# A change to a kernel

A Trainium2 kernel in raw Bass. Each change is traced through the code before it is run; then its result is given, and at the end why.

## The inputs

From the reference program:

~~~python
kernel_name = 'mk_adj_preln_d2_adj_r2_9b021c'
_drawn_inputs = setup_inputs
def setup_inputs(seed: int=0):
    np.random.seed(seed)
    _w = jnp.asarray
    def _rec_inputs():
        import jax
        import jax.numpy as jnp
        _gk = jax.random.key(seed)
        x = -0.0005207 + 1.001 * jax.random.normal(jax.random.fold_in(_gk, 1), (8192, 128), jnp.float32)
        _a = jax.random.bernoulli(jax.random.fold_in(_gk, 2), 0.00195312, (8192, 8192))
        _a = jnp.logical_or(_a, jnp.swapaxes(_a, -1, -2))
        _a = jnp.logical_or(_a, jnp.eye(8192, dtype=bool))
        adj = _a.astype(jnp.int32)
        return (x, adj)
    x, adj = _rec_inputs()
    def _L0_gnn_setup():
        import jax, jax.numpy as jnp
        import numpy as np
        N = 4096
        F_IN = 128
        F_OUT = 128
        ALPHA = 0.2
        NEG_BIG = -9000000000000000.0
        key = jax.random.key(seed)
        k1, k2, k3, k4 = jax.random.split(key, 4)
        h = jax.random.normal(k1, (N, F_IN), dtype=jnp.float32)
        adj = jax.random.randint(k2, (N, N), 0, 2, dtype=jnp.int32)
        W = jax.random.normal(k3, (F_IN, F_OUT), dtype=jnp.float32) * (1.414 / np.sqrt(F_IN))
        a = jax.random.normal(k4, (2 * F_OUT, 1), dtype=jnp.float32) * (1.414 / np.sqrt(2 * F_OUT))
        return {'h': h, 'adj': adj, 'W': W, 'a': a}
    _L0_gnn_all = _L0_gnn_setup()
    _L0_gnn_in = {k: v for k, v in _L0_gnn_all.items() if k in ('W', 'a')}
    del _L0_gnn_all
    def _L1_gnn_setup():
        import jax, jax.numpy as jnp
        import numpy as np
        N, D, H = (4096, 128, 128)
        KEEP_RATIO = 0.5
        TEMP = 1.0
        COS_EPS = 0.0001
        NEG = -9000000000000000.0
        def _cos_normalize(x):
            n = jnp.linalg.norm(x, axis=-1, keepdims=True)
            return x / jnp.maximum(n, COS_EPS)
        key = jax.random.key(seed)
        k1, k2, k3, k4 = jax.random.split(key, 4)
        features = jax.random.normal(k1, (N, D), dtype=jnp.float32)
        adj = jax.random.randint(k2, (N, N), 0, 2, dtype=jnp.int32)
        Wq = jax.random.normal(k3, (H, D), dtype=jnp.float32) * 0.001
        Wk = jax.random.normal(k4, (H, D), dtype=jnp.float32) * 0.001
        return {'features': features, 'adj': adj, 'Wq': Wq, 'Wk': Wk}
    _L1_gnn_all = _L1_gnn_setup()
    _L1_gnn_in = {k: v for k, v in _L1_gnn_all.items() if k in ('Wq', 'Wk')}
    del _L1_gnn_all
    return {'x': x, 'adj': adj, 'L0_gnn_W': _L0_gnn_in['W'], 'L0_gnn_a': _L0_gnn_in['a'], 'L1_gnn_Wq': _L1_gnn_in['Wq'], 'L1_gnn_Wk': _L1_gnn_in['Wk']}
def setup_inputs(seed=0):
    import zlib
    import numpy as np
    out = dict(_drawn_inputs(seed))
    spreads = {}
    factors = {}
    for name, (base, spread) in spreads.items():
        noise = np.random.default_rng([zlib.crc32(name.encode()), seed]).standard_normal(out[name].shape)
        drawn = base * np.exp(spread * noise) if base else spread * noise
        out[name] = jnp.asarray(drawn.astype(out[name].dtype))
    for name, factor in factors.items():
        out[name] = (out[name] * factor).astype(out[name].dtype)
    return out
~~~

## The kernel

This version passes the check below. Parts that the changes do not touch are left out, as marked.

~~~python
import numpy as np
import concourse.bass as bass
from concourse import mybir
from contextlib import ExitStack
F32, F16, I32 = mybir.dt.float32, mybir.dt.float16, mybir.dt.int32
ALU = mybir.AluOpType
ACT = mybir.ActivationFunctionType
AX = mybir.AxisListType
N, D, P = 8192, 128, 128
T = N // P
IW = 512
NI = N // IW
NJ = T // 2
STEP = 2048
RING = 4
LAG = 3
C0 = 1024
NC0 = N // C0
IT0 = C0 // P
G0 = T // (STEP // C0) // RING
IT1 = IW // P
SPREAD = 6
G1 = T // (STEP // IW) // RING
VW = D + 2
UW = 2 * D + 2
EPS = 1e-5
ALPHA = 0.2
LIFT = 30.0
EMPTY = 1e-36
COS_EPS = 1e-4
UNIT = 64.0
TINY = 1e-30
LN = ("diff", "total", "m2", "dsq", "between", "var", "rstd", "nbias")
EPI0 = ("den", "neg", "elu", "x1", "stats") + LN + ("hi", "lo")
EPI1 = ("some", "max", "recip", "scale", "keep", "kept", "y")
def graph_layers(nc, x, adj, w, wt, a, wqk, out):
    ctx = ExitStack()
    with ctx:
        def sb(name, shape, dt=F32):
            return ctx.enter_context(nc.sbuf_tensor(name, shape, dt))
        def sem(name):
            return ctx.enter_context(nc.semaphore(name))
        a_rows = nc.dram_tensor("a_rows", [T, P], F32, kind="Internal").ap()
        x1_dram = nc.dram_tensor("x1_dram", [P, N], F32, kind="Internal").ap()
        h_dram = nc.dram_tensor("h_dram", [P, N], F32, kind="Internal").ap()
        ident = sb("ident", [P, P])
# ... lines 47 to 54 left out
        ab_col = sb("ab_col", [P, 2, T])
        ab_max = sb("ab_max", [P, 2])
        ab_top = sb("ab_top", [P, 2])
        shift = sb("shift", [P, 6])
# ... lines 59 to 64 left out
        p_ring = sb("p_ring", [P, RING, STEP])
        r_ring = sb("r_ring", [P, 2, C0])
        v_buf = sb("v_buf", [P, T * VW])
        q_buf = sb("q_buf", [P, 2, N], F16)
        u_buf = sb("u_buf", [P, T, UW], F16)
        hl_buf = sb("hl_buf", [P, 2, RING, STEP], F16)
        v0 = v_buf[:, :].rearrange("p (t c) -> p t c", c=VW)
        k_buf = v_buf[:, 0:N].bitcast(F16).rearrange("p (s n) -> p s n", s=2)
        xs = q_buf[:, :, :].rearrange("p s n -> p (s n)").bitcast(F32)
        scratch = hl_buf[:, :, :, :].rearrange("p s r n -> p (s r n)").bitcast(F32)
        z_buf = scratch[:, 0:C0]
        e_buf = scratch[:, C0:2 * C0]
        h_buf = scratch[:, 2 * C0:3 * C0]
        flat = p_ring[:, :, :].rearrange("p r n -> p (r n)")
        h_ring = flat[:, 0:2 * IW].rearrange("p (r n) -> p r n", r=2)
        ht_ring = flat[:, 2 * IW:4 * IW].rearrange("p (r n) -> p r n", r=2)
        sq_buf = flat[:, 4 * IW:6 * IW]
        qk_ring = flat[:, 6 * IW:10 * IW].rearrange("p (r n) -> p r n", r=2)
        w_ext = flat[:, 10 * IW:10 * IW + VW]
        wt_sb = flat[:, 11 * IW:11 * IW + P]
        at_sb = flat[0:T, 12 * IW:12 * IW + P]
        stats1 = flat[:, 13 * IW:13 * IW + 6 * T].rearrange("p (t s) -> p t s", s=6)
        e_x1 = r_ring[:, 0, 0:IW]
        e_h = r_ring[:, 0, IW:2 * IW]
        e_t = r_ring[:, 1, 0:IW]
        e_y = r_ring[:, 1, IW:2 * IW]
        bank = ctx.enter_context(nc.psum_tensor("bank", [P, 8, 512], F32))
        s_w = sem("weights_in")
        s_x = [sem(f"x_in{i}") for i in range(4)]
# ... lines 94 to 97 left out
        s_stats = sem("ln1_statistics")
# ... lines 99 to 101 left out
        s_h1t = sem("h1t_ready")
# ... lines 103 to 105 left out
        s_ab = sem("ab_step")
        s_top = sem("ab_top_ready")
        s_exp0 = sem("factors_ready")
        s_at = sem("a_transposed")
        s_atc = sem("a_rows_copied")
        s_aw = sem("a_rows_written")
        s_rin = [sem("r_in0"), sem("r_in1")]
        s_r = sem("r_ready")
# ... lines 114 to 117 left out
        s_even = sem("even_tile_ready")
        s_p = sem("weights_ready")
        s_used = sem("weights_used")
        s_acc = sem("layer0_sums_ready")
        s_free = sem("layer0_sums_read")
# ... lines 123 to 125 left out
        s_hw = sem("h_written")
        s_hm = [sem("h_in0"), sem("h_in1")]
        s_ht = sem("ht_ready")
        s_htc = sem("ht_copied")
        s_qk = sem("qk_ready")
        s_sq = sem("squares_ready")
        s_n2 = sem("norm_step")
# ... lines 133 to 135 left out
        s_hi = sem("qk_high")
        s_lo = sem("qk_low")
# ... lines 138 to 149 left out
        def acc0(par, it):
            b, k = 3 * par + it // 3, it % 3
            return bank[:, b, k * (D + 1):(k + 1) * (D + 1)]
        def acc0_group(par, b):
            n = min(3, IT0 - 3 * b)
            return bank[:, 3 * par + b, 0:n * (D + 1)].rearrange("p (n c) -> p n c", n=n)
        def acc1(par, it):
            return bank[:, 4 + 2 * par + it // 2, (it % 2) * (D + 1):(it % 2 + 1) * (D + 1)]
        def p0(k):
            return p_ring[:, k, :].rearrange("p (b j n) -> p b j n", b=2, j=2)
        def chunks0(eng, chunk):
            chunk(0, 0)
            with eng.Fori(0, (NC0 - 2) // 2) as pair:
                chunk(2 * pair + 1, 1)
                chunk(2 * pair + 2, 0)
            chunk(NC0 - 1, 1)
# ... lines 166 to 171 left out
        SN0 = NC0 * G0
        @block.sync
        def _(sp):
            for i in range(4):
                q = slice(i * N // 4, (i + 1) * N // 4)
                sp.dma_start(xs[:, q], x[:, q]).then_inc(s_x[i], 16)
            sp.dma_start(w_ext[:, 0:D], w).then_inc(s_w, 16)
            sp.dma_start(wt_sb[:, :], wt).then_inc(s_w, 16)
            sp.dma_start(a_sb[:, :], a).then_inc(s_w, 16)
            sp.dma_start(wqk_sb[:, :], wqk).then_inc(s_w, 16)
            adj_lanes = adj.rearrange("b j p n -> p b j n")
            def load0(c, j, k):
                sp.dma_start(adj_ring[:, k, :].rearrange("p (b j n) -> p b j n", b=2, j=1),
                             adj_lanes[:, bass.ds(2 * c, 2), bass.ds(j, 1), :]).then_inc(s_adj[k], 16)
            def load1(i, j, k):
                sp.dma_start(adj_ring[:, k, :].rearrange("p (b j n) -> p b j n", b=1, j=2),
                             adj_lanes[:, bass.ds(i, 1), bass.ds(2 * j, 2), :]).then_inc(s_adj[k], 16)
            for k in range(RING):
                load0(0, k, k)
            sp.wait_ge(s_atc, 1)
            sp.dma_start(a_rows[:, :], at_sb[:, :]).then_inc(s_aw, 16)
            sp.wait_ge(s_aw, 16)
            a_flat = a_rows.rearrange("t p -> (t p)")
            def load_r(c, par):
                row = a_flat[bass.ds(c * C0, C0)].rearrange("(o n) -> o n", o=1)
                sp.dma_start(r_ring[:, par, :], row.to_broadcast([P, C0])).then_inc(s_rin[par], 16)
            load_r(0, 0)
            def chunk(c, par):
                first = isinstance(c, int) and c == 0
                last = isinstance(c, int) and c == NC0 - 1
                def group(g):
                    for k in range(RING):
                        sp.wait_ge(s_p, RING * (G0 * c + g - 1) + k + 1)
                        load0(c, RING * g + k, k)
                if not first:
                    group(0)
                if not last:
                    if not first:
                        sp.wait_ge(s_p, RING * G0 * c)
                    load_r(c + 1, 1 - par)
                with sp.Fori(0, G0 - 1) as h:
                    group(h + 1)
            chunks0(sp, chunk)
            sp.wait_ge(s_hw, 16 * (NC0 - 1))
            def load_h(g, r):
                sp.dma_start(h_ring[:, r, :], h_dram[:, bass.ds(g * IW, IW)]).then_inc(s_hm[r], 16)
            sp.wait_ge(s_used, RING * SN0)
            load_h(0, 0)
            load_h(1, 1)
            for k in range(RING):
                load1(0, k, k)
            with sp.Fori(0, NI // 2 - 2) as gg:
                for r in range(2):
                    sp.wait_ge(s_ht, 2 * gg + r + 1)
                    load_h(2 * gg + r + 2, r)
            sp.wait_ge(s_hw, 16 * NC0)
            for r in range(2):
                sp.wait_ge(s_ht, NI - 3 + r)
                load_h(NI - 2 + r, r)
            def chunk1(i, par):
                first = isinstance(i, int) and i == 0
                def group(g):
                    for k in range(RING):
                        sp.wait_ge(s_m, RING * (G1 * i + g - 1) + k + 1)
                        load1(i, RING * g + k, k)
# ... lines 237 to 242 left out
        def _(pool):
            nc.gpsimd.memset(ident[:, :], 0.0).then_inc(s_ident, 1)
            pool.wait_ge(s_ident, 1)
            nc.gpsimd.affine_select(out=ident[:, :], in_=ident[:, :], compare_op=ALU.not_equal, fill=1.0,
                                    base=0, pattern=[[-1, P]], channel_multiplier=1).then_inc(s_ident, 1)
            nc.gpsimd.memset(empty_w[:, :], EMPTY).then_inc(s_const, 1)
            nc.gpsimd.memset(u_buf[:, :, D:D + 2], 1.0).then_inc(s_const, 1)
            pool.wait_ge(s_ab, 4)
            nc.gpsimd.partition_all_reduce(ab_top[:, :], ab_max[:, :], P, bass.bass_isa.ReduceOp.max).then_inc(s_top, 1)
        @block.scalar
        def _(act):
            act.wait_ge(s_wa, 1)
            nc.scalar.activation(w_ext[:, D:VW], bank[:, 7, 0:2], ACT.Copy).then_inc(s_wa_sb, 1)
            def norm1(g, r):
                act.nop(nofuse=True)
# ... lines 258 to 262 left out
            def evac1(g, r):
                act.wait_ge(s_wh, g + 1)
                act.nop(nofuse=True)
                for b in range(2):
                    src = bank[:, 2 + 2 * r + b, 0:2 * VW].rearrange("p (n c) -> p n c", n=2)
                    ins = nc.scalar.activation(v0[:, bass.ds(4 * g + 2 * b, 2), :], src, ACT.Copy)
                ins.then_inc(s_whc, 1)
            for q in range(4):
# ... lines 271 to 277 left out
                with act.Fori(2 * q, 2 * q + (1 if q == 0 else 2)) as h:
                    for r in range(2):
                        g = 2 * h + r if q == 0 else 2 * h + r - 2
                        act.wait_ge(s_h1t, g + 1)
                        norm1(g + 2, r)
                        evac1(g, r)
            evac1(T // 4 - 2, 0)
            evac1(T // 4 - 1, 1)
            act.wait_ge(s_at, 1)
            nc.scalar.activation(at_sb[:, :], bank[0:T, 6, 0:P], ACT.Copy).then_inc(s_atc, 1)
            act.wait_ge(s_ab, 12)
            nc.scalar.activation(f_col[:, :], ab_col[:, 1, :], ACT.Exp, bias=shift[:, 2:3]).then_inc(s_exp0, 1)
            nc.scalar.activation(s_col[:, :], ab_col[:, 1, :], ACT.Exp, bias=shift[:, 3:4], scale=ALPHA).then_inc(s_exp0, 1)
            act.wait_ge(s_exp0, 2)
            nc.scalar.activation(ns_col[:, :], s_col[:, :], ACT.Copy, scale=-1.0).then_inc(s_exp0, 1)
            act.wait_ge(s_exp0, 3)
            def row_factor(c, par):
                act.wait_ge(s_rin[par], 16 * ((c - par) // 2 + 1) if isinstance(c, int) else 8 * (c - par) + 16)
                nc.scalar.activation(r_ring[:, par, :], r_ring[:, par, :], ACT.Exp, bias=shift[:, 4:5],
                                     scale=1.0 - ALPHA).then_inc(s_r, 1)
            row_factor(0, 0)
            def epilogue(c, par):
                at = lambda step: len(EPI0) * c + EPI0.index(step) + 1
                def quotient():
                    act.wait_ge(s_ev, at("den"))
                    for it in range(IT0):
                        ins = nc.scalar.activation(z_buf[:, it * P:(it + 1) * P], acc0(par, it)[:, 0:D], ACT.Copy,
                                                   scale=den[:, 0, it:it + 1])
                    ins.then_inc(s_free, 1)
                def exponential():
                    act.wait_ge(s_ev, at("neg"))
                    nc.scalar.activation(e_buf, e_buf, ACT.Exp).then_inc(s_ea, 1)
                def root():
                    act.wait_ge(s_ev, at("x1"))
                    act.dma_start(x1_dram[:, bass.ds(c * C0, C0)], xs[:, bass.ds(c * C0, C0)]).then_inc(s_x1w, 16)
                    act.wait_ge(s_ev, at("var"))
                    nc.scalar.activation(small[:, 4, 0:IT0], small[:, 3, 0:IT0], ACT.Sqrt).then_inc(s_ea, 1)
                def normalised():
                    act.wait_ge(s_ev, at("nbias"))
                    if not (isinstance(c, int) and c == 0):
                        act.wait_ge(s_hw, 16 * c)
                    act.nop(nofuse=True)
                    for it in range(IT0):
                        ins = nc.scalar.activation(h_buf[:, it * P:(it + 1) * P], xs[:, bass.ds(c * C0 + it * P, P)],
                                                   ACT.Relu, bias=nbias[:, it:it + 1], scale=rstd[:, it:it + 1])
                    ins.then_inc(s_ea, 1)
                    act.wait_ge(s_ea, 3 * c + 3)
                    act.dma_start(h_dram[:, bass.ds(c * C0, C0)], h_buf).then_inc(s_hw, 16)
                return quotient, exponential, root, normalised
            def chunk(c, par):
                first = isinstance(c, int) and c == 0
                last = isinstance(c, int) and c == NC0 - 1
                parts = {} if first else {(g + 1, 1): part for g, part in enumerate(epilogue(c - 1, 1 - par))}
                if not last:
                    parts[SPREAD - 1, 1] = lambda: row_factor(c + 1, 1 - par)
                def group(g, peeled=False):
                    for k in range(RING):
                        n = RING * (G0 * c + g) + k
                        j = 2 * (RING * g + k) + 1
                        if not (first and peeled):
                            act.wait_ge(s_used, n - RING + 1)
                            act.nop(nofuse=True)
                        dst = p0(k)[:, :, 1, :]
                        row = r_ring[:, par, :].rearrange("p (b n) -> p b n", b=2)
                        nc.scalar.activation(dst, row, ACT.Relu, bias=ns_col[:, bass.ds(j, 1)],
                                             scale=f_col[:, bass.ds(j, 1)]).then_inc(s_half, 1)
                        act.wait_ge(s_half, n + 1)
                        act.nop(nofuse=True)
                        nc.scalar.activation(dst, dst, ACT.Identity, bias=s_col[:, bass.ds(j, 1)]).then_inc(s_odd, 1)
                        if isinstance(g, int) and (g, k) in parts:
                            parts[g, k]()
                if first:
                    act.wait_ge(s_r, 1)
                else:
                    act.wait_ge(s_r, c + 1)
                for g in range(SPREAD):
                    group(g, peeled=(g == 0))
                with act.Fori(0, G0 - SPREAD) as h:
                    group(h + SPREAD)
            chunks0(act, chunk)
            quotient, exponential, ln_root, normalised = epilogue(NC0 - 1, 1)
            quotient()
            act.wait_ge(s_x1w, 16 * (NC0 - 1))
            def copy_ht(g, r):
                act.wait_ge(s_ht, g + 1)
                nc.scalar.activation(ht_ring[:, r, :], bank[:, r, :], ACT.Copy).then_inc(s_htc, 1)
            def square(g, r):
                act.wait_ge(s_qk, g + 1)
                nc.scalar.activation(sq_buf, bank[:, 2 + 2 * r:4 + 2 * r, :].rearrange("p b n -> p (b n)"),
                                     ACT.Square).then_inc(s_sq, 1)
            def high(g):
                act.wait_ge(s_qt, g + 1)
                act.nop(nofuse=True)
                nc.scalar.activation(q_buf[:, 0, bass.ds(g * IW, IW)], bank[:, 6, :], ACT.Copy).then_inc(s_hi, 1)
                nc.scalar.activation(k_buf[:, 0, bass.ds(g * IW, IW)], bank[:, 7, :], ACT.Copy).then_inc(s_hi, 1)
            def root(g):
                act.wait_ge(s_n2, 3 * g + 1)
                nc.scalar.activation(norm[:, 1, :], norm[:, 0, :], ACT.Sqrt).then_inc(s_nr, 1)
            def block_of(g, r):
                copy_ht(g + 1, r)
                act.wait_ge(s_n2, 3 * (g - 1) + 1)
                square(g, 1 - r)
                root(g)
                high(g - 1)
            copy_ht(0, 0)
            copy_ht(1, 1)
            exponential()
            square(0, 0)
            root(0)
            block_of(1, 0)
            ln_root()
            block_of(2, 1)
            normalised()
            block_of(3, 0)
            block_of(4, 1)
            act.wait_ge(s_x1w, 16 * NC0)
            with act.Fori(0, NI // 2 - 3) as gg:
                for r in range(2):
                    block_of(2 * gg + r + 5, r)
            act.wait_ge(s_n2, 3 * (NI - 2) + 1)
            square(NI - 1, 1)
            root(NI - 1)
            high(NI - 2)
            high(NI - 1)
            def exps(n, k):
                for hf in range(2):
                    act.wait_ge(s_s, 2 * n + hf + 1)
                    nc.scalar.activation(p_ring[:, k, hf * 1024:(hf + 1) * 1024],
                                         bank[:, 2 * hf:2 * hf + 2, :].rearrange("p b n -> p (b n)"), ACT.Exp,
                                         scale=1.0 / (UNIT * UNIT)).then_inc(s_e, 1)
            def high_part(n, k):
                act.wait_ge(s_m, n + 1)
# ... lines 410 to 412 left out
                def quotient():
                    act.wait_ge(s_fv, at("scale"))
                    for it in range(IT1):
                        ins = nc.scalar.activation(e_t[:, it * P:(it + 1) * P], acc1(par, it)[:, 0:D], ACT.Copy,
                                                   scale=den[:, 3, it:it + 1])
                    ins.then_inc(s_ofree, 1)
# ... lines 419 to 446 left out
        def _(dve):
            V = nc.vector
# ... lines 449 to 461 left out
            def scale_bias(lo, hi, at, done):
                V.reciprocal(rstd[:, lo:hi], small[:, 4, lo:hi]).then_inc(done, 1)
                dve.wait_ge(done, at("rstd"))
                V.scalar_tensor_tensor(nbias[:, lo:hi], small[:, 1, lo:hi], -0.5, rstd[:, lo:hi],
                                       ALU.mult, ALU.mult).then_inc(done, 1)
            def copy_h1t(g, r, start=False):
                dve.wait_ge(s_h1t, g + 1)
                if not start:
                    dve.wait_ge(s_wh, g - 1)
                V.tensor_copy(ht_ring[:, r, :], bank[:, r, :]).then_inc(s_h1c, 1)
            ln_at = lambda q: (lambda step: len(LN) * q + LN.index(step) + 1)
            def statistics(q):
                dve.wait_ge(s_x[q], 16)
                with dve.Fori(4 * q, 4 * q + 4) as g:
                    for k in range(4):
                        t = 4 * g + k
                        ins = V.bn_stats(stats1[:, bass.ds(t, 1), :].rearrange("p o s -> p (o s)"),
                                         xs[:, bass.ds(t * P, P)])
                    ins.then_inc(s_stats, 1)
                dve.wait_ge(s_stats, 4 * (q + 1))
                variance(stats1, 16 * q, 16 * q + 16, ln_at(q), s_stat)
            for q in range(4):
                statistics(q)
                dve.wait_ge(s_sd, q + 1)
                scale_bias(16 * q, 16 * q + 16, ln_at(q), s_stat)
                if q:
                    with dve.Fori(0, 2) as h:
                        for r in range(2):
                            copy_h1t(4 * q - 2 + 2 * h + r, r)
                else:
                    copy_h1t(0, 0, True)
                    copy_h1t(1, 1, True)
            copy_h1t(T // 4 - 2, 0)
            copy_h1t(T // 4 - 1, 1)
            dve.wait_ge(s_whc, T // 4)
            V.tensor_copy(ab_col[:, 0, :], v0[:, :, D]).then_inc(s_ab, 1)
            V.tensor_copy(ab_col[:, 1, :], v0[:, :, D + 1]).then_inc(s_ab, 1)
            dve.wait_ge(s_ab, 2)
            V.reduce_max(ab_max[:, 0:1], ab_col[:, 0, :], AX.X).then_inc(s_ab, 1)
            V.reduce_max(ab_max[:, 1:2], ab_col[:, 1, :], AX.X).then_inc(s_ab, 1)
            V.memset(v0[:, :, D], 1.0).then_inc(s_ab, 1)
            dve.wait_ge(s_top, 1)
            top_a, top_b = ab_top[:, 0:1], ab_top[:, 1:2]
            V.tensor_tensor(shift[:, 0:1], top_a, top_b, ALU.add).then_inc(s_ab, 1)
            V.tensor_scalar(shift[:, 2:3], top_b, -1.0, LIFT, ALU.mult, ALU.add).then_inc(s_ab, 1)
            V.tensor_scalar(shift[:, 3:4], top_b, -ALPHA, 2 * LIFT, ALU.mult, ALU.add).then_inc(s_ab, 1)
            V.tensor_scalar(shift[:, 4:5], top_b, 1.0 - ALPHA, LIFT, ALU.mult, ALU.add).then_inc(s_ab, 1)
            dve.wait_ge(s_ab, 9)
            V.tensor_scalar(shift[:, 1:2], shift[:, 0:1], 1.0 - ALPHA, 0.0, ALU.mult, ALU.max).then_inc(s_ab, 1)
            dve.wait_ge(s_ab, 10)
            V.tensor_tensor(shift[:, 3:4], shift[:, 3:4], shift[:, 1:2], ALU.subtract).then_inc(s_ab, 1)
# ... lines 513 to 555 left out
                def group(g, peeled=False):
                    for k in range(RING):
                        turn = G0 * c + g
                        n = RING * turn + k
                        j = 2 * (RING * g + k)
                        if not (first and peeled):
                            dve.wait_ge(s_used, n - RING + 1)
                        row = r_ring[:, par, :].rearrange("p (b n) -> p b n", b=2)
                        V.tensor_scalar(p0(k)[:, :, 0, :], row, f_col[:, bass.ds(j, 1)], s_col[:, bass.ds(j, 1)],
                                        ALU.mult, ALU.max).then_inc(s_even, 1)
                        dve.wait_ge(s_even, n + 1)
                        dve.wait_ge(s_odd, n + 1)
                        dve.wait_ge(s_adj[k], 16 * (turn + 1))
                        V.scalar_tensor_tensor(p_ring[:, k, :], adj_ring[:, k, :], 0.0, p_ring[:, k, :],
                                               ALU.is_gt, ALU.mult).then_inc(s_p, 1)
                        if isinstance(g, int) and (g, k) in parts:
                            parts[g, k]()
# ... lines 573 to 580 left out
            denominators, negative, residual, scales, split = epilogue(NC0 - 1, 1)
            denominators()
            negative()
            def norms(g, r):
                dve.wait_ge(s_sq, g + 1)
                V.reduce_sum(norm[:, 0, :], sq_buf.rearrange("p (v f) -> p v f", f=D), AX.X).then_inc(s_n2, 1)
            def scaled(g, r, start=False):
                dve.wait_ge(s_nr, g + 1)
                if not start:
                    dve.wait_ge(s_qt, g - 1)
                V.tensor_scalar(norm[:, 2, :], norm[:, 1, :], COS_EPS, 1.0 / UNIT, ALU.max, ALU.mult).then_inc(s_n2, 1)
                dve.wait_ge(s_n2, 3 * g + 2)
                V.reciprocal(norm[:, 3, :], norm[:, 2, :]).then_inc(s_n2, 1)
                dve.wait_ge(s_n2, 3 * g + 3)
                src = bank[:, 2 + 2 * r:4 + 2 * r, :].rearrange("p b n -> p (b n)").rearrange("p (v f) -> p v f", f=D)
                V.tensor_tensor(qk_ring[:, r, :].rearrange("p (v f) -> p v f", f=D), src,
                                norm[:, 3, :].unsqueeze(2).to_broadcast([P, 8, D]), ALU.mult).then_inc(s_qn, 1)
            def low(g):
                for i, buf in enumerate((q_buf, k_buf)):
                    dve.wait_ge(s_hi, 2 * g + i + 1)
                    at = bass.ds(g * IW, IW)
                    V.tensor_tensor(buf[:, 1, at], bank[:, 6 + i, :], buf[:, 0, at], ALU.subtract).then_inc(s_lo, 1)
            def block_of(g, r, start=False):
                norms(g, 1 - r)
                scaled(g, 1 - r, start)
                low(g - 1)
            norms(0, 0)
            scaled(0, 0, True)
            residual()
            block_of(1, 0, True)
            scales()
            block_of(2, 1)
            split()
            block_of(3, 0)
            block_of(4, 1)
            with dve.Fori(0, NI // 2 - 3) as gg:
                for r in range(2):
                    block_of(2 * gg + r + 5, r)
            norms(NI - 1, 1)
            scaled(NI - 1, 1)
            low(NI - 2)
            low(NI - 1)
            def mask(n, k, turn):
                dve.wait_ge(s_e, 2 * n + 2)
                dve.wait_ge(s_adj[k], 16 * (SN0 + turn + 1))
                V.scalar_tensor_tensor(p_ring[:, k, :], adj_ring[:, k, :], 0.0, p_ring[:, k, :],
                                       ALU.is_gt, ALU.mult).then_inc(s_m, 1)
# ... lines 628 to 680 left out
        def _(pe):
            mm = nc.tensor.matmul
            pe.wait_ge(s_w, 64)
            mm(bank[:, 7, 0:2], wt_sb[:, :], a_sb[:, :], start=True, stop=True).then_inc(s_wa, 1)
            pe.wait_ge(s_ident, 2)
            def transpose(src, r, done):
                for k in range(4):
                    f = slice(k * P, (k + 1) * P)
                    ins = nc.tensor.transpose(bank[:, r, f], src[:, r, f], ident[:, :])
                ins.then_inc(done, 1)
            def t1(g, r, start=False):
                pe.wait_ge(s_h1, g + 1)
                if not start:
                    pe.wait_ge(s_h1c, g - 1)
                transpose(h_ring, r, s_h1t)
            def project(g, r, start=False):
                pe.wait_ge(s_h1c, g + 1)
                if not start:
                    pe.wait_ge(s_whc, g - 1)
                for k in range(4):
                    ins = mm(bank[:, 2 + 2 * r + k // 2, (k % 2) * VW:(k % 2 + 1) * VW],
                             ht_ring[:, r, k * P:(k + 1) * P], w_ext[:, :], start=True, stop=True)
                ins.then_inc(s_wh, 1)
# ... lines 704 to 713 left out
                    t1(2 * gg + r + 4, r)
            project(T // 4 - 2, 0)
            project(T // 4 - 1, 1)
            pe.wait_ge(s_ab, 1)
            nc.tensor.transpose(bank[0:T, 6, 0:P], ab_col[:, 0, :], ident[:, :]).then_inc(s_at, 1)
            pe.wait_ge(s_whc, T // 4)
            pe.wait_ge(s_const, 2)
            def chunk(c, par):
                first = isinstance(c, int) and c == 0
                def group(g, peeled=False):
                    for k in range(RING):
                        pe.wait_ge(s_p, RING * (G0 * c + g) + k + 1)
                        for jj in range(2):
                            j = 2 * (RING * g + k) + jj
                            for it in range(IT0):
                                start = peeled and k == 0 and jj == 0 and it % 3 == 0
                                f = slice((it % 4) * P, (it % 4 + 1) * P)
                                ins = mm(acc0(par, it), p0(k)[:, it // 4, jj, f], v_buf[:, bass.ds(j * VW, D + 1)],
                                         start=start, stop=False, skip_group_check=True)
                        ins.then_inc(s_used, 1)
                group(0, peeled=True)
                with pe.Fori(0, G0 - 1) as h:
                    group(h + 1)
                if first:
                    pe.wait_ge(s_vsum, 1)
                for it in range(IT0):
                    ins = mm(acc0(par, it), empty_w[:, :], v_sum[:, :], start=False, stop=True, skip_group_check=True)
                ins.then_inc(s_acc, 1)
            chunks0(pe, chunk)
            def t2(g, r, start=False):
                pe.wait_ge(s_hm[r], 8 * (g - r) + 16)
                if not start:
                    pe.wait_ge(s_htc, g - 1)
                transpose(h_ring, r, s_ht)
            def qk(g, r, start=False):
                pe.wait_ge(s_htc, g + 1)
                if not start:
                    pe.wait_ge(s_qn, g - 1)
                for k in range(4):
                    ins = mm(bank[:, 2 + 2 * r + k // 2, (k % 2) * 2 * D:(k % 2 + 1) * 2 * D],
                             ht_ring[:, r, k * P:(k + 1) * P], wqk_sb[:, :], start=True, stop=True)
                ins.then_inc(s_qk, 1)
            def t3(g, r, start=False):
                pe.wait_ge(s_qn, g + 1)
                if not start:
                    pe.wait_ge(s_lo, 2 * g)
                for k in range(4):
                    for i in range(2):
                        v = (2 * k + i) * D
                        ins = nc.tensor.transpose(bank[:, 6 + i, k * P:(k + 1) * P], qk_ring[:, r, v:v + D], ident[:, :])
                ins.then_inc(s_qt, 1)
            t2(0, 0, True)
            t2(1, 1, True)
            pe.wait_ge(s_free, NC0)
            qk(0, 0, True)
            t2(2, 0)
            qk(1, 1, True)
            t3(0, 0, True)
            t2(3, 1)
            qk(2, 0)
            t3(1, 1)
            with pe.Fori(0, NI // 2 - 2) as gg:
                for r in range(2):
                    g = 2 * gg + r + 3
                    t2(g + 1, r)
                    qk(g, 1 - r)
                    t3(g - 1, r)
            qk(NI - 1, 1)
            t3(NI - 2, 0)
            t3(NI - 1, 1)
            parts = ((0, 0), (0, 1), (1, 0))
            def scores(i, g, k, start):
                n = RING * (G1 * i + g) + k
                for hf in range(2):
                    if not start:
                        pe.wait_ge(s_e, 2 * (n - 1) + hf + 1)
                    for m in range(2):
                        j = 4 * (RING * g + k) + 2 * hf + m
# ... lines 792 to 826 left out
def kernel(x, adj, L0_gnn_W, L0_gnn_a, L1_gnn_Wq, L1_gnn_Wk):
# ... lines 828 to 841 left out
    args = [nc.dram_tensor(n, v.shape, mybir.dt.from_np(v.dtype), kind="ExternalInput").ap() for n, v in arrays.items()]
    args.append(nc.dram_tensor("out", (P, N), F32, kind="ExternalOutput").ap())
# ... lines 844 to 848 left out
~~~

## The check

Each version is built for the chip and then run in the instruction-level simulator with its race detector on. The run must end, and the outputs must be finite and agree with the reference within bounds. A version can fail by a data race, a semaphore race, a deadlock, NaN or inf, wrong values, a read of memory that it has not written, or a refusal by the build. The simulator fills memory that was never written with NaN and refuses most reads of bytes that still belong to an earlier tile.

## Change 1, to the kernel above

~~~diff
--- before.py
+++ after.py
@@ -76,14 +76,14 @@
         e_buf = scratch[:, C0:2 * C0]
         h_buf = scratch[:, 2 * C0:3 * C0]
         flat = p_ring[:, :, :].rearrange("p r n -> p (r n)")
-        h_ring = flat[:, 0:2 * IW].rearrange("p (r n) -> p r n", r=2)
-        ht_ring = flat[:, 2 * IW:4 * IW].rearrange("p (r n) -> p r n", r=2)
-        sq_buf = flat[:, 4 * IW:6 * IW]
-        qk_ring = flat[:, 6 * IW:10 * IW].rearrange("p (r n) -> p r n", r=2)
-        w_ext = flat[:, 10 * IW:10 * IW + VW]
-        wt_sb = flat[:, 11 * IW:11 * IW + P]
-        at_sb = flat[0:T, 12 * IW:12 * IW + P]
-        stats1 = flat[:, 13 * IW:13 * IW + 6 * T].rearrange("p (t s) -> p t s", s=6)
+        h_ring = scratch[:, 6 * IW:8 * IW].rearrange("p (r n) -> p r n", r=2)
+        ht_ring = scratch[:, 8 * IW:10 * IW].rearrange("p (r n) -> p r n", r=2)
+        sq_buf = scratch[:, 10 * IW:12 * IW]
+        qk_ring = scratch[:, 12 * IW:16 * IW].rearrange("p (r n) -> p r n", r=2)
+        w_ext = flat[:, 0:VW]
+        wt_sb = flat[:, IW:IW + P]
+        at_sb = scratch[0:T, 15 * IW:15 * IW + P]
+        stats1 = flat[:, 3 * IW:3 * IW + 6 * T].rearrange("p (t s) -> p t s", s=6)
         e_x1 = r_ring[:, 0, 0:IW]
         e_h = r_ring[:, 0, IW:2 * IW]
         e_t = r_ring[:, 1, 0:IW]
@@ -106,6 +106,7 @@
         s_ab = sem("ab_step")
         s_top = sem("ab_top_ready")
         s_exp0 = sem("factors_ready")
+        s_ab0 = sem("a_broadcast")
         s_at = sem("a_transposed")
         s_atc = sem("a_rows_copied")
         s_aw = sem("a_rows_written")
@@ -153,6 +154,12 @@
         def acc0_group(par, b):
             n = min(3, IT0 - 3 * b)
             return bank[:, 3 * par + b, 0:n * (D + 1)].rearrange("p (n c) -> p n c", n=n)
+        def ht_bank(r):
+            return bank[:, 6 + r, :]
+        def qk_banks(r):
+            return bank[:, 2 * r:2 * r + 2, :].rearrange("p b n -> p (b n)")
+        def qkt_bank(i):
+            return bank[:, 4 + i, :]
         def acc1(par, it):
             return bank[:, 4 + 2 * par + it // 2, (it % 2) * (D + 1):(it % 2 + 1) * (D + 1)]
         def p0(k):
@@ -172,13 +179,16 @@
         SN0 = NC0 * G0
         @block.sync
         def _(sp):
-            for i in range(4):
+            def load_x(i):
                 q = slice(i * N // 4, (i + 1) * N // 4)
                 sp.dma_start(xs[:, q], x[:, q]).then_inc(s_x[i], 16)
+            load_x(0)
             sp.dma_start(w_ext[:, 0:D], w).then_inc(s_w, 16)
             sp.dma_start(wt_sb[:, :], wt).then_inc(s_w, 16)
             sp.dma_start(a_sb[:, :], a).then_inc(s_w, 16)
             sp.dma_start(wqk_sb[:, :], wqk).then_inc(s_w, 16)
+            for i in range(1, 4):
+                load_x(i)
             adj_lanes = adj.rearrange("b j p n -> p b j n")
             def load0(c, j, k):
                 sp.dma_start(adj_ring[:, k, :].rearrange("p (b j n) -> p b j n", b=2, j=1),
@@ -195,7 +205,8 @@
             def load_r(c, par):
                 row = a_flat[bass.ds(c * C0, C0)].rearrange("(o n) -> o n", o=1)
                 sp.dma_start(r_ring[:, par, :], row.to_broadcast([P, C0])).then_inc(s_rin[par], 16)
-            load_r(0, 0)
+            def load_h(g, r):
+                sp.dma_start(h_ring[:, r, :], h_dram[:, bass.ds(g * IW, IW)]).then_inc(s_hm[r], 16)
             def chunk(c, par):
                 first = isinstance(c, int) and c == 0
                 last = isinstance(c, int) and c == NC0 - 1
@@ -209,16 +220,16 @@
                     if not first:
                         sp.wait_ge(s_p, RING * G0 * c)
                     load_r(c + 1, 1 - par)
-                with sp.Fori(0, G0 - 1) as h:
+                with sp.Fori(0, G0 - 2) as h:
                     group(h + 1)
+                if last:
+                    sp.wait_ge(s_hw, 16 * (NC0 - 1))
+                    load_h(0, 0)
+                    load_h(1, 1)
+                group(G0 - 1)
             chunks0(sp, chunk)
-            sp.wait_ge(s_hw, 16 * (NC0 - 1))
-            def load_h(g, r):
-                sp.dma_start(h_ring[:, r, :], h_dram[:, bass.ds(g * IW, IW)]).then_inc(s_hm[r], 16)
-            sp.wait_ge(s_used, RING * SN0)
-            load_h(0, 0)
-            load_h(1, 1)
             for k in range(RING):
+                sp.wait_ge(s_p, RING * (SN0 - 1) + k + 1)
                 load1(0, k, k)
             with sp.Fori(0, NI // 2 - 2) as gg:
                 for r in range(2):
@@ -247,7 +258,7 @@
                                     base=0, pattern=[[-1, P]], channel_multiplier=1).then_inc(s_ident, 1)
             nc.gpsimd.memset(empty_w[:, :], EMPTY).then_inc(s_const, 1)
             nc.gpsimd.memset(u_buf[:, :, D:D + 2], 1.0).then_inc(s_const, 1)
-            pool.wait_ge(s_ab, 4)
+            pool.wait_ge(s_ab, 2)
             nc.gpsimd.partition_all_reduce(ab_top[:, :], ab_max[:, :], P, bass.bass_isa.ReduceOp.max).then_inc(s_top, 1)
         @block.scalar
         def _(act):
@@ -284,7 +295,7 @@
             evac1(T // 4 - 2, 0)
             evac1(T // 4 - 1, 1)
             act.wait_ge(s_at, 1)
-            nc.scalar.activation(at_sb[:, :], bank[0:T, 6, 0:P], ACT.Copy).then_inc(s_atc, 1)
+            nc.scalar.activation(at_sb[:, :], bank[0:T, 5, 0:P], ACT.Copy).then_inc(s_atc, 1)
             act.wait_ge(s_ab, 12)
             nc.scalar.activation(f_col[:, :], ab_col[:, 1, :], ACT.Exp, bias=shift[:, 2:3]).then_inc(s_exp0, 1)
             nc.scalar.activation(s_col[:, :], ab_col[:, 1, :], ACT.Exp, bias=shift[:, 3:4], scale=ALPHA).then_inc(s_exp0, 1)
@@ -292,10 +303,12 @@
             nc.scalar.activation(ns_col[:, :], s_col[:, :], ACT.Copy, scale=-1.0).then_inc(s_exp0, 1)
             act.wait_ge(s_exp0, 3)
             def row_factor(c, par):
-                act.wait_ge(s_rin[par], 16 * ((c - par) // 2 + 1) if isinstance(c, int) else 8 * (c - par) + 16)
+                act.wait_ge(s_rin[par], 8 * c + 8 * par)
                 nc.scalar.activation(r_ring[:, par, :], r_ring[:, par, :], ACT.Exp, bias=shift[:, 4:5],
                                      scale=1.0 - ALPHA).then_inc(s_r, 1)
-            row_factor(0, 0)
+            act.wait_ge(s_ab0, 1)
+            nc.scalar.activation(r_ring[:, 0, :], bank[:, 6:8, :].rearrange("p b n -> p (b n)"), ACT.Exp,
+                                 bias=shift[:, 4:5], scale=1.0 - ALPHA).then_inc(s_r, 1)
             def epilogue(c, par):
                 at = lambda step: len(EPI0) * c + EPI0.index(step) + 1
                 def quotient():
@@ -354,48 +367,47 @@
                     group(g, peeled=(g == 0))
                 with act.Fori(0, G0 - SPREAD) as h:
                     group(h + SPREAD)
+            def copy_ht(g, r):
+                act.wait_ge(s_ht, g + 1)
+                nc.scalar.activation(ht_ring[:, r, :], ht_bank(r), ACT.Copy).then_inc(s_htc, 1)
             chunks0(act, chunk)
+            copy_ht(0, 0)
+            copy_ht(1, 1)
             quotient, exponential, ln_root, normalised = epilogue(NC0 - 1, 1)
             quotient()
             act.wait_ge(s_x1w, 16 * (NC0 - 1))
-            def copy_ht(g, r):
-                act.wait_ge(s_ht, g + 1)
-                nc.scalar.activation(ht_ring[:, r, :], bank[:, r, :], ACT.Copy).then_inc(s_htc, 1)
             def square(g, r):
                 act.wait_ge(s_qk, g + 1)
-                nc.scalar.activation(sq_buf, bank[:, 2 + 2 * r:4 + 2 * r, :].rearrange("p b n -> p (b n)"),
-                                     ACT.Square).then_inc(s_sq, 1)
+                nc.scalar.activation(sq_buf, qk_banks(r), ACT.Square).then_inc(s_sq, 1)
             def high(g):
                 act.wait_ge(s_qt, g + 1)
                 act.nop(nofuse=True)
-                nc.scalar.activation(q_buf[:, 0, bass.ds(g * IW, IW)], bank[:, 6, :], ACT.Copy).then_inc(s_hi, 1)
-                nc.scalar.activation(k_buf[:, 0, bass.ds(g * IW, IW)], bank[:, 7, :], ACT.Copy).then_inc(s_hi, 1)
+                nc.scalar.activation(q_buf[:, 0, bass.ds(g * IW, IW)], qkt_bank(0), ACT.Copy).then_inc(s_hi, 1)
+                nc.scalar.activation(k_buf[:, 0, bass.ds(g * IW, IW)], qkt_bank(1), ACT.Copy).then_inc(s_hi, 1)
             def root(g):
                 act.wait_ge(s_n2, 3 * g + 1)
                 nc.scalar.activation(norm[:, 1, :], norm[:, 0, :], ACT.Sqrt).then_inc(s_nr, 1)
-            def block_of(g, r):
-                copy_ht(g + 1, r)
-                act.wait_ge(s_n2, 3 * (g - 1) + 1)
-                square(g, 1 - r)
+            def block_of(g, r, head=False):
                 root(g)
-                high(g - 1)
-            copy_ht(0, 0)
-            copy_ht(1, 1)
+                square(g + 1, 1 - r)
+                copy_ht(g + 2, r)
+                if not head:
+                    high(g - 1)
+            square(0, 0)
             exponential()
-            square(0, 0)
-            root(0)
-            block_of(1, 0)
+            block_of(0, 0, head=True)
             ln_root()
-            block_of(2, 1)
+            block_of(1, 1)
+            block_of(2, 0)
             normalised()
-            block_of(3, 0)
-            block_of(4, 1)
+            block_of(3, 1)
             act.wait_ge(s_x1w, 16 * NC0)
             with act.Fori(0, NI // 2 - 3) as gg:
                 for r in range(2):
-                    block_of(2 * gg + r + 5, r)
-            act.wait_ge(s_n2, 3 * (NI - 2) + 1)
+                    block_of(2 * gg + r + 4, r)
+            root(NI - 2)
             square(NI - 1, 1)
+            high(NI - 3)
             root(NI - 1)
             high(NI - 2)
             high(NI - 1)
@@ -469,36 +481,42 @@
                 if not start:
                     dve.wait_ge(s_wh, g - 1)
                 V.tensor_copy(ht_ring[:, r, :], bank[:, r, :]).then_inc(s_h1c, 1)
+            TG = T // 4
             ln_at = lambda q: (lambda step: len(LN) * q + LN.index(step) + 1)
-            def statistics(q):
-                dve.wait_ge(s_x[q], 16)
-                with dve.Fori(4 * q, 4 * q + 4) as g:
-                    for k in range(4):
-                        t = 4 * g + k
-                        ins = V.bn_stats(stats1[:, bass.ds(t, 1), :].rearrange("p o s -> p (o s)"),
-                                         xs[:, bass.ds(t * P, P)])
-                    ins.then_inc(s_stats, 1)
+            def statistics(g):
+                if g >= TG:
+                    return
+                if g % 4 == 0:
+                    dve.wait_ge(s_x[g // 4], 16)
+                for t in range(4 * g, 4 * g + 4):
+                    ins = V.bn_stats(stats1[:, t, :], xs[:, t * P:(t + 1) * P])
+                ins.then_inc(s_stats, 1)
+            def quarter_variance(q):
                 dve.wait_ge(s_stats, 4 * (q + 1))
                 variance(stats1, 16 * q, 16 * q + 16, ln_at(q), s_stat)
-            for q in range(4):
-                statistics(q)
+            def quarter_scales(q):
                 dve.wait_ge(s_sd, q + 1)
                 scale_bias(16 * q, 16 * q + 16, ln_at(q), s_stat)
-                if q:
-                    with dve.Fori(0, 2) as h:
-                        for r in range(2):
-                            copy_h1t(4 * q - 2 + 2 * h + r, r)
-                else:
-                    copy_h1t(0, 0, True)
-                    copy_h1t(1, 1, True)
-            copy_h1t(T // 4 - 2, 0)
-            copy_h1t(T // 4 - 1, 1)
+            for g in range(4):
+                statistics(g)
+            quarter_variance(0)
+            statistics(4)
+            quarter_scales(0)
+            statistics(5)
+            for q in range(4):
+                for g in range(4 * q, 4 * q + 4):
+                    copy_h1t(g, g % 2, start=(g < 2))
+                    if g % 4 == 2 and q < 3:
+                        quarter_scales(q + 1)
+                    statistics(g + 6)
+                    if g % 4 == 1 and q < 3:
+                        quarter_variance(q + 1)
             dve.wait_ge(s_whc, T // 4)
+            V.reduce_max(ab_max[:, 0:1], v0[:, :, D], AX.X).then_inc(s_ab, 1)
+            V.reduce_max(ab_max[:, 1:2], v0[:, :, D + 1], AX.X).then_inc(s_ab, 1)
             V.tensor_copy(ab_col[:, 0, :], v0[:, :, D]).then_inc(s_ab, 1)
             V.tensor_copy(ab_col[:, 1, :], v0[:, :, D + 1]).then_inc(s_ab, 1)
-            dve.wait_ge(s_ab, 2)
-            V.reduce_max(ab_max[:, 0:1], ab_col[:, 0, :], AX.X).then_inc(s_ab, 1)
-            V.reduce_max(ab_max[:, 1:2], ab_col[:, 1, :], AX.X).then_inc(s_ab, 1)
+            dve.wait_ge(s_ab, 4)
             V.memset(v0[:, :, D], 1.0).then_inc(s_ab, 1)
             dve.wait_ge(s_top, 1)
             top_a, top_b = ab_top[:, 0:1], ab_top[:, 1:2]
@@ -581,7 +599,7 @@
             denominators, negative, residual, scales, split = epilogue(NC0 - 1, 1)
             denominators()
             negative()
-            def norms(g, r):
+            def norms(g):
                 dve.wait_ge(s_sq, g + 1)
                 V.reduce_sum(norm[:, 0, :], sq_buf.rearrange("p (v f) -> p v f", f=D), AX.X).then_inc(s_n2, 1)
             def scaled(g, r, start=False):
@@ -592,32 +610,29 @@
                 dve.wait_ge(s_n2, 3 * g + 2)
                 V.reciprocal(norm[:, 3, :], norm[:, 2, :]).then_inc(s_n2, 1)
                 dve.wait_ge(s_n2, 3 * g + 3)
-                src = bank[:, 2 + 2 * r:4 + 2 * r, :].rearrange("p b n -> p (b n)").rearrange("p (v f) -> p v f", f=D)
+                src = qk_banks(r).rearrange("p (v f) -> p v f", f=D)
                 V.tensor_tensor(qk_ring[:, r, :].rearrange("p (v f) -> p v f", f=D), src,
                                 norm[:, 3, :].unsqueeze(2).to_broadcast([P, 8, D]), ALU.mult).then_inc(s_qn, 1)
             def low(g):
                 for i, buf in enumerate((q_buf, k_buf)):
                     dve.wait_ge(s_hi, 2 * g + i + 1)
                     at = bass.ds(g * IW, IW)
-                    V.tensor_tensor(buf[:, 1, at], bank[:, 6 + i, :], buf[:, 0, at], ALU.subtract).then_inc(s_lo, 1)
-            def block_of(g, r, start=False):
-                norms(g, 1 - r)
-                scaled(g, 1 - r, start)
-                low(g - 1)
-            norms(0, 0)
-            scaled(0, 0, True)
+                    V.tensor_tensor(buf[:, 1, at], qkt_bank(i), buf[:, 0, at], ALU.subtract).then_inc(s_lo, 1)
+            def block_of(g, r, head=False):
+                norms(g)
+                if not head:
+                    low(g - 2)
+                scaled(g, r, start=head)
+            block_of(0, 0, head=True)
             residual()
-            block_of(1, 0, True)
+            block_of(1, 1, head=True)
             scales()
-            block_of(2, 1)
+            block_of(2, 0)
             split()
-            block_of(3, 0)
-            block_of(4, 1)
-            with dve.Fori(0, NI // 2 - 3) as gg:
+            block_of(3, 1)
+            with dve.Fori(0, NI // 2 - 2) as gg:
                 for r in range(2):
-                    block_of(2 * gg + r + 5, r)
-            norms(NI - 1, 1)
-            scaled(NI - 1, 1)
+                    block_of(2 * gg + r + 4, r)
             low(NI - 2)
             low(NI - 1)
             def mask(n, k, turn):
@@ -683,16 +698,16 @@
             pe.wait_ge(s_w, 64)
             mm(bank[:, 7, 0:2], wt_sb[:, :], a_sb[:, :], start=True, stop=True).then_inc(s_wa, 1)
             pe.wait_ge(s_ident, 2)
-            def transpose(src, r, done):
+            def transpose(dst, src, done):
                 for k in range(4):
                     f = slice(k * P, (k + 1) * P)
-                    ins = nc.tensor.transpose(bank[:, r, f], src[:, r, f], ident[:, :])
+                    ins = nc.tensor.transpose(dst[:, f], src[:, f], ident[:, :])
                 ins.then_inc(done, 1)
             def t1(g, r, start=False):
                 pe.wait_ge(s_h1, g + 1)
                 if not start:
                     pe.wait_ge(s_h1c, g - 1)
-                transpose(h_ring, r, s_h1t)
+                transpose(bank[:, r, :], h_ring[:, r, :], s_h1t)
             def project(g, r, start=False):
                 pe.wait_ge(s_h1c, g + 1)
                 if not start:
@@ -714,10 +729,19 @@
                     t1(2 * gg + r + 4, r)
             project(T // 4 - 2, 0)
             project(T // 4 - 1, 1)
-            pe.wait_ge(s_ab, 1)
-            nc.tensor.transpose(bank[0:T, 6, 0:P], ab_col[:, 0, :], ident[:, :]).then_inc(s_at, 1)
+            pe.wait_ge(s_ab, 3)
+            for t in range(IT0):
+                ins = nc.tensor.transpose(bank[:, 6 + t // 4, (t % 4) * P:(t % 4 + 1) * P],
+                                          ab_col[:, 0, t:t + 1].to_broadcast([P, P]), ident[:, :])
+            ins.then_inc(s_ab0, 1)
+            nc.tensor.transpose(bank[0:T, 5, 0:P], ab_col[:, 0, :], ident[:, :]).then_inc(s_at, 1)
             pe.wait_ge(s_whc, T // 4)
             pe.wait_ge(s_const, 2)
+            def t2(g, r, start=False):
+                pe.wait_ge(s_hm[r], 8 * (g - r) + 16)
+                if not start:
+                    pe.wait_ge(s_htc, g - 1)
+                transpose(ht_bank(r), h_ring[:, r, :], s_ht)
             def chunk(c, par):
                 first = isinstance(c, int) and c == 0
                 def group(g, peeled=False):
@@ -732,25 +756,24 @@
                                          start=start, stop=False, skip_group_check=True)
                         ins.then_inc(s_used, 1)
                 group(0, peeled=True)
-                with pe.Fori(0, G0 - 1) as h:
+                with pe.Fori(0, G0 - 2) as h:
                     group(h + 1)
+                if isinstance(c, int) and c == NC0 - 1:
+                    t2(0, 0, True)
+                    t2(1, 1, True)
+                group(G0 - 1)
                 if first:
                     pe.wait_ge(s_vsum, 1)
                 for it in range(IT0):
                     ins = mm(acc0(par, it), empty_w[:, :], v_sum[:, :], start=False, stop=True, skip_group_check=True)
                 ins.then_inc(s_acc, 1)
             chunks0(pe, chunk)
-            def t2(g, r, start=False):
-                pe.wait_ge(s_hm[r], 8 * (g - r) + 16)
-                if not start:
-                    pe.wait_ge(s_htc, g - 1)
-                transpose(h_ring, r, s_ht)
             def qk(g, r, start=False):
                 pe.wait_ge(s_htc, g + 1)
                 if not start:
                     pe.wait_ge(s_qn, g - 1)
                 for k in range(4):
-                    ins = mm(bank[:, 2 + 2 * r + k // 2, (k % 2) * 2 * D:(k % 2 + 1) * 2 * D],
+                    ins = mm(qk_banks(r)[:, k * 2 * D:(k + 1) * 2 * D],
                              ht_ring[:, r, k * P:(k + 1) * P], wqk_sb[:, :], start=True, stop=True)
                 ins.then_inc(s_qk, 1)
             def t3(g, r, start=False):
@@ -760,24 +783,22 @@
                 for k in range(4):
                     for i in range(2):
                         v = (2 * k + i) * D
-                        ins = nc.tensor.transpose(bank[:, 6 + i, k * P:(k + 1) * P], qk_ring[:, r, v:v + D], ident[:, :])
+                        ins = nc.tensor.transpose(qkt_bank(i)[:, k * P:(k + 1) * P], qk_ring[:, r, v:v + D], ident[:, :])
                 ins.then_inc(s_qt, 1)
-            t2(0, 0, True)
-            t2(1, 1, True)
-            pe.wait_ge(s_free, NC0)
             qk(0, 0, True)
             t2(2, 0)
+            pe.wait_ge(s_free, NC0)
             qk(1, 1, True)
+            t2(3, 1)
             t3(0, 0, True)
-            t2(3, 1)
-            qk(2, 0)
-            t3(1, 1)
             with pe.Fori(0, NI // 2 - 2) as gg:
                 for r in range(2):
-                    g = 2 * gg + r + 3
-                    t2(g + 1, r)
-                    qk(g, 1 - r)
-                    t3(g - 1, r)
+                    g = 2 * gg + r + 2
+                    qk(g, r)
+                    t2(g + 2, r)
+                    t3(g - 1, 1 - r)
+            qk(NI - 2, 0)
+            t3(NI - 3, 1)
             qk(NI - 1, 1)
             t3(NI - 2, 0)
             t3(NI - 1, 1)
~~~

### Trace

1. Hunks in order.
- Views: `h_ring`, `ht_ring`, `sq_buf`, `qk_ring`, `at_sb` move from `p_ring` to `scratch` (`hl_buf`); `w_ext`, `wt_sb`, `stats1` move within `flat`.
- New `s_ab0`; helpers `ht_bank` (6,7), `qk_banks` (0-3), `qkt_bank` (4,5).
- sync: x loads reordered, `load_r(0, 0)` dropped, `load_h(0/1)` inside the last chunk, `load1` gated on `s_p`.
- pool: waits `s_ab` 2.
- scalar: a-transpose read from bank 5, new `row_factor` count, first row factor from banks 6-7, `copy_ht` earlier, `block_of` rotated.
- vector: statistics interleaved, reductions before copies, `block_of` rotated.
- tensor: eight broadcast transposes, `t2(0)`, `t2(1)` inside the last chunk, rotated qk/t2/t3.

2. Extents. `hl_buf` has 2*4*2048 = 16384 fp16 = 8192 fp32 = 16*IW. z/e/h take 0..6 IW, then 6-8, 8-10, 10-12, 12-16. `at_sb` at 15*IW lies in `qk_ring` slot 1. `flat`: `stats1` ends at 1536+384 = 1920, below 2048, so it and the weights sit in `p_ring` slot 0. No overflow and no overlap among live views.

3. Does layer 0 write slot 0 while `w_ext` or `stats1` is live? Scalar reaches `p0(0)` only after `act.wait_ge(s_ab0, 1)`; PE increments it after all projects, and the vector engine's variances precede `s_ab` 12. Vector's own writes follow its reads. `at_sb` is read by the DMA counted in `s_aw`; `load_r` follows it, and `scaled(1)` is a whole layer later. Closed.

4. Statistics counts. Before the loop statistics 0-5 and variance(0), scales(0). At g=1, statistics(7), then `quarter_variance(1)` waits `s_stats` 8, exactly issued. At g=5, 12; at g=9, 16. Steps remain var(q), scales(q), so `ln_at` holds. Can scales(1), placed after copy 2, stall? Copy 2 uses quarter 0's norm1(2). Scalar leaves q=0 after evac1(1), which needs copy 1, and its root for q=1 needs variance(1), issued right after copy 1. For q=2: evac1(5) needs copy 5, variance(2) follows copy 5, and copy 6 needs norm1(6) from quarter 1. No cycle in the printed lines; the root lines of that loop are left out.

5. `s_ab`. Maxima are 1 and 2, copies 3 and 4, memset 5 after `dve.wait_ge(s_ab, 4)`; shifts 6-9, then 10, 11 and 12 as before. Pool at 2 has both maxima. PE at 3 has `ab_col[:, 0, :]`. The memset of `v0[:, :, D]` follows all four readers.

6. Broadcast transposes. Input [p, j] = a[p, t]; out[j, p] = a[p, t], at bank 6+t//4, column (t%4)*128+p. Flat column is 128t+p, the order of `a_rows`, for t 0..7 = 1024 nodes. Operands are fp32 SBUF to fp32 PSUM; each output is inside one bank. `w_ext[:, D:VW]` was read from bank 7 long before. The a-transpose uses bank 5, which project used; `s_ab` 3 follows `dve.wait_ge(s_whc, T // 4)`, so evac1 is finished. Chunk 1's accumulator reuses bank 5 after weights that depend on scalar's later work.

7. `s_rin`. Loads now: par 1 for c=1,3,5,7, par 0 for c=2,4,6. Waits 8c+8par: c=1 gives 16, c=2 gives 16, c=3 gives 32, c=6 gives 48, c=7 gives 64. Each is the full count after that load. `s_r` still starts at 1.

8. Last chunk on sync. G0=8: group 0, loop 1..6, wait `s_hw` 112, load_h twice, group 7. The 112 comes from chunk 6's `normalised` at scalar's (4,1), needing adjacency only up to about turn 5. Loaded through 6, so no cycle. Chunk 7's increment cannot precede it, since chunk 7 needs group 7. Blocks 0 and 1 are chunk 0, already written. `h_ring` is outside z/e/h. `load1` waits `s_p` 252+k+1, after the mask read that slot.

9. PE in that chunk: t2(0), t2(1) wait `s_hm` 16 each and write banks 6,7, away from open groups in 3-5, so no has_written bits of those groups are cleared (the Trainium skill's PSUM page limits the clearing to the bank and quadrants written). Scalar's first-row read of banks 6,7 is far earlier.

10. qk(0) has no `s_free` wait. Banks 0,1 held chunk 6's sums. `s_htc` 1 is issued after scalar's chunk 7, including quotient of chunk 6, itself after "den". Bank 3 is touched by qk(1), after `pe.wait_ge(s_free, NC0)`; t3(0) on banks 4,5 is after it too. Closed.

11. Head by hand. Scalar: copy 0, 1, quotient, square 0, exponential, root 0, square 1, copy 2, ln_root, root 1, square 2, copy 3, high 0. Vector: norms 0, scaled 0, residual, norms 1, scaled 1, scales, norms 2, low 0, scaled 2. PE: qk0, t2(2), qk1, t2(3), t3(0), qk2, t2(4), t3(1), qk3. qk2 needs `s_htc` 3 and `s_qn` 1: available. t3(1) needs `s_lo` 2, from low(0), after high(0): available.
Does ln_root now cycle? It waits "x1" and "var" before root(1), while vector's scaled(1) waits `s_nr` 2. If "var" came from `scales`, both would stop. The bodies of residual and scales are left out; the printed scalar part pattern (root between residual and scales) fits "var" in residual, but no printed line proves it.

12. Middle, g=8. root(8) needs norms(8), fed by square(8). square(9) needs qk(9), needing copy 9 and scaled(7). Between, t3(7) needs low(6), which is in vector block 8 after norms(8). copy_ht(10) needs t2(10), which needs `s_htc` 9. `sq_buf`: square(9) follows norms(8) through root's wait. ht_ring: copy 10 follows `s_qk` 10, so qk(8) is finished. qk_ring: scaled(8) waits `s_qt` 7, t3(6) finished. qk banks: qk(10) waits `s_qn` 9, scaled(8) finished.

13. Tail. Scalar blocks 0..13 give copy to 15, square to 14, high to 12; then root 14, square 15, high 13, root 15, high 14, 15. Vector blocks 0..15 give low to 13, then 14, 15. PE loop g=2..13 gives t2 to 15, t3 to 12; then qk14, t3(13), qk15, t3(14), t3(15). All sixteen each. t3(14) needs `s_lo` 28, low(13) in block 15: fine.

14. Collisions and layer 1. High and low share banks 4,5 per index and are ordered by `s_hi`; t3(g+1) waits `s_lo`. Scores reuse banks 0-3 after t3(15), which waited `s_qn` 16. Sums in banks 4,5 need masks, and vector issues those after low(15); the PE wait lines are left out. `hl_buf` writes in `high_part` wait `s_m`, after high(15), hence after PE finished `qk_ring`.
q_buf over xs: low(12) reaches xs column 4096+3072 = 7168; scalar's `act.wait_ge(s_x1w, 16 * NC0)` precedes high(12). Closed.

15. Weighing. Every printed count and reuse closes. The riskiest new access is qk(0) writing banks 0,1 without `s_free`, closed by `s_htc` following chunk 6's quotient. The residual doubt is the unseen home of "var". The forecast is a pass.

Verdict before the run: it passes the check (chance of passing: 86 in 100).

### Result

The version passed the check.

## Why change 1 passed

A near version failed with a data race:

~~~text
RaceCondition: Single-core race (core 0)
WRITE(p_ring) without proper synchronization with prior op READ(p_ring) that updates a_rows_written to 16, but this WRITE only waited on a_rows_written >= 0. The prior op is SDMA packets on HWDGE queue of SP (qSPDynamicHW) engines 0,1,2,3,4,5,6,7,8,9,10,11,12,13,14,15 (#12 on engine 0).
Prior Instruction I-65 :  SP DMACopy wait:S[a_rows_copied]>=1 out=[dt.float32@a_rows_set:[[128, 64], [1, 128]]] in=[dt.float32@p_ring_set+1024:[[8192, 64], [1, 128]]] queue=qSPDynamicHW mode=Copy oob_is_err=True cce_op=AluOpType.bypass single_packet=False ant_dge_precooked=False  update:S[a_rows_written]+=16
[cut]
~~~

From that version to this one:

~~~diff
--- before.py
+++ after.py
@@ -83,5 +83,5 @@
         w_ext = flat[:, 0:VW]
         wt_sb = flat[:, IW:IW + P]
-        at_sb = flat[0:T, 2 * IW:2 * IW + P]
+        at_sb = scratch[0:T, 15 * IW:15 * IW + P]
         stats1 = flat[:, 3 * IW:3 * IW + 6 * T].rearrange("p (t s) -> p t s", s=6)
         e_x1 = r_ring[:, 0, 0:IW]
~~~

The easiest place to break is the read of `at_sb` by `sp.dma_start(a_rows[:, :], at_sb[:, :])`. In the kernel before the change, `at_sb` lay in slot 3 of `p_ring`. The first row factor waited for `load_r(0, 0)`, which sync issued only after `sp.wait_ge(s_aw, 16)`, so no layer 0 weight could be written before that read had ended.

Change 1 takes the first row factor from PSUM behind `act.wait_ge(s_ab0, 1)`. That count says nothing about the DMA. The near version kept `at_sb` at `2 * IW`, which is element 1024 of `p_ring` and matches `p_ring_set+1024` in the message. Columns 1024 to 1151 belong to `p0(0)[:, :, 0, :]`, so the unnamed writer is likely vector's first `V.tensor_scalar`. It had waited only on `a_rows_written >= 0`.

The line `at_sb = scratch[0:T, 15 * IW:15 * IW + P]` removes the overlap. The next writer there is `scaled(1)`, into slot 1 of `qk_ring`. It comes after `s_aw`, `load_r(1, 1)`, `row_factor(1, 1)` and all of layer 0. The deciding rule comes from the message and the code: a compute instruction's write over bytes that a DMA reads must be ordered after that DMA's completion.

On a chip. No chip run of this version is shown, and a pass in the simulator leaves that open.

The trace in hindsight. The forecast was right. Steps 2 and 3 decided it: step 2 placed `at_sb` in `scratch`, inside slot 1 of `qk_ring`, and step 3 ordered its reuse through `s_aw`, `load_r` and `scaled(1)`. Neither step said that dropping `load_r(0, 0)` had removed the old protection, and step 15 ranked qk(0) as the riskiest access instead.

The recount agrees on `s_rin` targets of 16, 16, 32, 48 and 64 for chunks 1, 2, 3, 6 and 7, on `s_hw` 112, and on sixteen blocks for each routine.

Step 11 rested on the left-out bodies of `residual` and `scales`; the pass settles that `ln_root` does not deadlock there. Steps 4 and 14 also leaned on left-out lines, and the clean run settles those doubts for the simulator only.

To carry over. When a first pass stops waiting for a DMA round trip, list every buffer that this wait also protected, and check that the DMA's source does not share bytes with what the earlier start now writes.
